# A change to a kernel

A Trainium2 kernel in raw Bass. Each change is traced through the code before it is run; then its result is given, and at the end why.

## The inputs

From the reference program:

~~~python
kernel_name = 'mk_adj_preln_d2_adj_r2_7ee320'
~~~

The reference program's inputs, by name, type and shape:

~~~text
x: float32 [8192, 128]
adj: float32 [8192, 8192]
L0_gnn_W: float32 [128, 128]
L0_gnn_b: float32 [128]
L1_gnn_gcn_w: float32 [128, 128]
L1_gnn_gcn_b: float32 [128]
L1_gnn_ln_g: float32 [128]
L1_gnn_ln_b: float32 [128]
L1_gnn_w_in: float32 [128, 512]
L1_gnn_conv_w: float32 [256, 4]
L1_gnn_conv_b: float32 [256]
L1_gnn_w_xp: float32 [256, 40]
L1_gnn_w_dt: float32 [8, 256]
L1_gnn_b_dt: float32 [256]
L1_gnn_A_log: float32 [256, 16]
L1_gnn_D_skip: float32 [256]
L1_gnn_w_out: float32 [256, 128]
~~~

## The kernel

This version passes the check below. Parts that the changes do not touch are left out, as marked.

~~~python
from contextlib import ExitStack
import concourse.bass as bass
from concourse import mybir
P = 128
N = 8192
F = 128
DI = 256
DS = 16
RANK = 8
HALVES = DI // P
# ... lines 11 to 25 stand in the diff
KP = 3 * NBC
KD = KP + RANK
CONV = 4
# ... lines 29 to 35 stand in the diff
def pass_a_order(i):
    lower, upper = list(range(BPS * i)), list(range(BPS * (i + 1), NB))
    total, products = len(lower) + len(upper), len(lower)
    return [(lower if (n + 1) * products // total > n * products // total else upper).pop(0) for n in range(total)]
# ... lines 40 to 45 stand in the diff
    loads += [("C", i, s) for i in range(NS) for s in range(BPS * (i + 1))]
    load_at = {key: q for q, key in enumerate(loads)}
    adds_at, blocks_at = {}, {}
    adds = blocks = 0
    for i in range(NS):
        for n, s in enumerate(pass_a_order(i)):
            adds += n > 0
            adds_at[load_at["A", i, s]] = adds + (n == 0)
            if s < BPS * i:
                blocks += 1
                blocks_at[load_at["A", i, s]] = blocks
# ... lines 57 to 76 stand in the diff
        if n == 5 and 0 <= k - 1 < NCH:
# ... lines 78 to 82 left out
    misc_at = {key: m for m, key in enumerate(misc)}
    with ExitStack() as ctx:
        def sb(name, shape, dt=F32):
            return ctx.enter_context(nc.sbuf_tensor(name, shape, dt))
        def sem(name):
            return ctx.enter_context(nc.semaphore(name))
        ring = sb("ring", [P, RING, BLOCK])
# ... lines 90 to 103 stand in the diff
        top[0] = after_xs
        s0 = work(STRIP)
        pre = work(STRIP)
        x1 = [work(STRIP) for _ in range(2)]
        l1_stage = work(STRIP)
        top[0] = 0
        def work2(*dims):
            size = 1
            for d in dims:
                size *= d
            v = work(size)
# ... lines 115 to 122 stand in the diff
        cv = work2(HALVES, T)
        u = [work2(HALVES, T) for _ in range(2)]
        sz = [work2(HALVES, T) for _ in range(2)]
        bcv = work2(T)
        dt = [work2(HALVES, T) for _ in range(2)]
        w = [work2(HALVES, T) for _ in range(2)]
# ... lines 129 to 135 stand in the diff
        ident = sb("ident", [P, P])
        pick = sb("pick", [KP, NBC], BF16)
        ones = sb("ones", [P, 1])
        w0t_sb = sb("w0t_sb", [P, F])
        b0_sb = sb("b0_sb", [P, F])
        gw_sb = sb("gw_sb", [P, F])
        gb_sb = sb("gb_sb", [P, F])
        ln_sb = sb("ln_sb", [P, 2])
        w_in_sb = sb("w_in_sb", [P, 2 * DI])
        conv_sb = sb("conv_sb", [P, HALVES, CONV])
        cols_sb = sb("cols_sb", [P, 3, HALVES])
# ... lines 147 to 151 left out
        dcol = sb("dcol", [P, N // P])
# ... lines 153 to 158 left out
        ps = ctx.enter_context(nc.psum_tensor("ps", [P, 8, MM], F32))
        acc0 = [ps[:, 0:2, :], ps[:, 2:4, :]]
        ps_deg = ps[:, 4, 0:TPS]
        acc1 = ps[:, 4:6, :]
        ps_w = ps[:, 6:8, :]
# ... lines 164 to 171 stand in the diff
        xs_in = [sem(f"xs_in{i}") for i in range(2)]
# ... lines 173 to 176 left out
        blocks_done = sem("blocks_done")
        diag_done = sem("diag_done")
# ... lines 179 to 182 left out
        normed = sem("normed")
        h0_ready = sem("h0_ready")
        part_ready = sem("part_ready")
        layer0_sum = sem("layer0_sum")
        s0_ready = sem("s0_ready")
        w_done = sem("w_done")
        x1_ready = sem("x1_ready")
# ... lines 190 to 196 stand in the diff
        act_step = sem("act_step")
        conv_done = sem("conv_done")
        u_ready = sem("u_ready")
        sz_ready = sem("sz_ready")
        parts_ready = sem("parts_ready")
        ex_ready = sem("ex_ready")
        w1_ready = sem("w1_ready")
# ... lines 204 to 211 stand in the diff
        state_saved = sem("state_saved")
        mult_done = sem("mult_done")
# ... lines 214 to 222 left out
        def tile_of(h, t):
            return h[:, t * F:(t + 1) * F]
        def rows(v, n):
# ... lines 226 to 231 stand in the diff
            (ident[:, :], ident_in), (w0t_sb[:, :], w0t), (b0_sb[:, :], b0.to_broadcast([P, F])),
            (gw_sb[:, :], gcn_w), (gb_sb[:, :], gcn_b.to_broadcast([P, F])),
            (ln_sb[:, 0:1], ln_g), (ln_sb[:, 1:2], ln_b), (w_in_sb[:, :], w_in),
# ... lines 235 to 240 left out
        def _(sp):
            def load(q):
                _, i, s = loads[q]
                old = q - RING
                if old >= 0:
                    if old in adds_at:
# ... lines 247 to 252 stand in the diff
                for s in pass_a_order(i):
                    load(load_at["A", i, s])
                for b in range(BPS):
                    if i:
                        sp.wait_ge(adds_done, adds_per_strip * i)
# ... lines 258 to 266 stand in the diff
            nc.gpsimd.memset(minus_half[:, :], -0.5).then_inc(consts_done, 1)
# ... lines 268 to 278 left out
            for g in range(FIRST_SLOT, LAST_SLOT):
# ... lines 280 to 282 left out
                if 0 <= k < NCH:
                    buf = hs[g % HSB]
# ... lines 285 to 292 stand in the diff
                        even = hs[(g - 1) % HSB]
                        nc.gpsimd.tensor_tensor(even, even, buf, ALU.add).then_inc(pair_done, 1)
        @block.vector
        def _(dve):
            steps = [0]
            def step(ins):
                steps[0] += 1
                ins.then_inc(dve_step, 1)
                dve.wait_ge(dve_step, steps[0])
            powers = [0]
            def norm_stats(tiles):
                n = len(tiles)
                for t, v in enumerate(tiles):
                    ins = nc.vector.bn_stats(stats[:, t, :], v)
                step(ins)
                for t in range(n):
                    ins = nc.vector.bn_aggr(mv[:, t, :], stats[:, t, :])
                step(ins)
                powers[0] += 1
                nc.vector.tensor_scalar(base[:, 0:n], mv[:, 0:n, 1], LN_EPS, None, ALU.add).then_inc(base_ready, 1)
            def norm_bias(n):
                dve.wait_ge(pow_done, powers[0])
                nc.vector.scalar_tensor_tensor(nmr[:, 0:n], mv[:, 0:n, 0], -1.0, rstd[:, 0:n],
                                               ALU.mult, ALU.mult).then_inc(norm_ready, 1)
# ... lines 317 to 325 left out
            for i in range(NS):
                order = [("ring", load_at["A", i, s]) for s in pass_a_order(i)] + [("diag", b) for b in range(BPS)]
                def arrived(where):
                    kind, q = where
                    if kind == "ring":
                        dve.wait_ge(ring_in[q % RING], 16 * (q // RING + 1))
                        return ring[:, q % RING, :]
                    dve.wait_ge(diag_in[q], 16 * (i + 1))
                    return diag[:, q, :]
# ... lines 335 to 352 left out
                nc.vector.tensor_scalar(base[:, :], ps_deg, DEG_EPS, None, ALU.add).then_inc(base_ready, 1)
                dve.wait_ge(pow_done, powers[0])
                deg = dcol[:, i * TPS:(i + 1) * TPS]
                nc.vector.tensor_copy(deg, rstd[:, :]).then_inc(norm_ready, 1)
                dve.wait_ge(norm_ready, powers[0])
# ... lines 358 to 389 stand in the diff
                    dve.wait_ge(b_ready, g + 1)
# ... lines 391 to 396 left out
                    if k:
                        dve.wait_ge(state_saved, g - DS + 1)
                    if g // 2 >= HSB // 2:
                        dve.wait_ge(nsum_done, g // 2 - HSB // 2 + 1)
# ... lines 401 to 415 stand in the diff
                        dve.wait_ge(misc_full, misc_at["out", qk - 1] + 1)
                    for h in range(HALVES):
                        ins = nc.vector.scalar_tensor_tensor(yg[:, h, :], u[qk % 2][:, h, :], cols_sb[:, 2, h:h + 1],
                                                             y_ps[:, h, :], ALU.mult, ALU.add)
                    ins.then_inc(y_free, 1)
                    dve.wait_ge(y_free, qk + 1)
                    nc.vector.tensor_tensor(yg, yg, sz[qk % 2], ALU.mult).then_inc(yg_ready, 1)
                if n == 4 and pk < NCH:
# ... lines 424 to 430 stand in the diff
                    dve.wait_ge(normed, NORM_C + pk)
                    norm_stats([gbuf[:, t, :] for t in range(CT)])
                if n == 5 and pk < NCH:
                    norm_bias(CT)
# ... lines 435 to 441 stand in the diff
                    xc = xcp[pk % 2][:, h, :]
                    if pk:
# ... lines 444 to 451 left out
                    for tap in range(1, CONV):
                        ins = nc.vector.scalar_tensor_tensor(acc, xc[:, 1 + tap:1 + tap + T],
# ... lines 454 to 457 left out
                if n == 12 and pk < NCH:
# ... lines 459 to 464 stand in the diff
                    step(ins)
                    third = slice(2 * NBC, 3 * NBC)
                    step(nc.vector.tensor_tensor(bcv[third, :], bcv[third, :], pb[third, :], ALU.subtract))
                    nc.vector.tensor_copy(pb[third, :], bcv[third, :]).then_inc(parts_ready, 1)
# ... lines 469 to 482 left out
        def _(pe):
            def arrived(q):
                pe.wait_ge(ring_in[q % RING], 16 * (q // RING + 1))
                return ring[:, q % RING, :]
            def product(acc, h, s, blk, start, stop, todo=None):
                for a in range(JT):
                    for c in range(STRIP // MM):
                        last = nc.tensor.matmul(acc[:, c, :], tile_of(h, JT * s + a),
                                                blk[:, a * STRIP + c * MM:a * STRIP + (c + 1) * MM],
# ... lines 492 to 507 stand in the diff
                for t in range(TPS):
                    for a in range(JT):
                        last = nc.tensor.matmul(ps_deg[:, t:t + 1],
# ... lines 511 to 526 stand in the diff
                    src = s0
                for t in range(TPS):
                    last = nc.tensor.matmul(ps_w[:, t // CT, t % CT * F:(t % CT + 1) * F],
                                            src[:, t * P:(t + 1) * P], w0t_sb[:, :], start=True, stop=True)
# ... lines 531 to 566 stand in the diff
                    q = load_at["C", i, s]
                    blk = arrived(q) if (a, c) == (0, 0) else ring[:, q % RING, :]
                    if (s, a, c) == (0, 0, 0):
                        pe.wait_ge(normed, NORM_C)
# ... lines 571 to 575 left out
                    if (a, c) == (JT - 1, STRIP // MM - 1):
# ... lines 577 to 584 stand in the diff
                pk, qk = k + 1, k - 1
                if 0 <= g + 1 < NCH * DS:
# ... lines 587 to 589 left out
                        pe.wait_ge(dbu_done, g)
# ... lines 591 to 600 stand in the diff
                    first = G % (DS // 2) == 0
                    if first and G:
                        pe.wait_ge(y_free, G // (DS // 2))
# ... lines 604 to 608 left out
                    last.then_inc(nsum_done, 1)
# ... lines 610 to 624 stand in the diff
                                                    wo_sb[:, h, :], start=h == 0, stop=h == HALVES - 1)
                    last.then_inc(misc_full, 1)
# ... lines 627 to 645 stand in the diff
                        last.then_inc(misc_full, 1)
# ... lines 647 to 653 stand in the diff
        @block.scalar
        def _(act):
            for dst, src in weight_loads:
                act.dma_start(dst, src).then_inc(weights_in, 16)
            def load_xs(n, i):
                act.dma_start(xs[n % 2], x[:, i * STRIP:(i + 1) * STRIP]).then_inc(xs_in[n % 2], 16)
            def normalise(src, dst, n, func):
                for t in range(n):
                    last = nc.scalar.activation(dst[t], src[t], func, bias=nmr[:, t:t + 1], scale=rstd[:, t:t + 1])
                last.then_inc(normed, 1)
            load_xs(0, 0)
            load_xs(1, 1)
            act.wait_ge(weights_in, 16 * n_weights)
# ... lines 667 to 673 stand in the diff
                          [tile_of(h0, i * TPS + t) for t in range(TPS)], TPS, ACT.Relu)
                act.wait_ge(normed, i + 1)
                m = i + 2
                load_xs(m, m if m < NS else 2 * NS - 1 - m)
# ... lines 678 to 691 stand in the diff
                normalise([tile_of(x1[n % 2], t) for t in range(TPS)],
                          [tile_of(h1, i * TPS + t) for t in range(TPS)], TPS, ACT.Relu)
# ... lines 694 to 701 stand in the diff
                act.wait_ge(x1_out[b], 16 * NS // 2)
            act.wait_ge(l1_out, 16 * (NS - 1))
            act.wait_ge(w_done, NS)
            act.wait_ge(normed, NORM_C)
            for g in range(FIRST_SLOT, LAST_SLOT):
                k, n = divmod(g, DS)
# ... lines 708 to 717 stand in the diff
                        act.wait_ge(scan_done, 2 * g)
                    for h in range(HALVES):
# ... lines 720 to 738 stand in the diff
                        act.wait_ge(norm_ready, 3 * NS + pk + 1)
# ... lines 740 to 764 stand in the diff
                        act.wait_ge(act_step, pk + 1)
                        nc.scalar.activation(ex, ex, ACT.Exp, scale=-1.0).then_inc(ex_ready, 1)
                    if n == 13:
                        act.wait_ge(w1_ready, pk + 1)
                        nc.scalar.activation(w1, w1, ACT.Ln).then_inc(log_ready, 1)
                if n == 6 and 0 <= qk < NCH:
                    act.wait_ge(misc_free, misc_at["out", qk] + 1)
                    act.dma_start(rows(out[:, qk * T:(qk + 1) * T], CT), x1t[qk % 2]).then_inc(out_done[qk % 2], 16)
            for b in range(2):
                act.wait_ge(out_done[b], 16 * NCH // 2)
# ... lines 775 to 814 left out
~~~

## The check

Each version is built for the chip and then run in the instruction-level simulator with its race detector on. The run must end, and the outputs must be finite and agree with the reference within bounds. A version can fail by a data race, a semaphore race, a deadlock, NaN or inf, wrong values, a read of memory that it has not written, or a refusal by the build. The simulator fills memory that was never written with NaN and refuses most reads of bytes that still belong to an earlier tile.

## Change 1, to the kernel above

~~~diff
--- before.py
+++ after.py
@@ -11,15 +11,16 @@
 STRIP = 1024
 NS = N // STRIP
 TPS = STRIP // P
-BJ = 512
+BJ = 256
 JT = BJ // P
 NB = N // BJ
 BPS = STRIP // BJ
 BLOCK = JT * STRIP
 MM = 512
-RING = 4
+RING = 7
 T = 512
 NCH = N // T
+ARENA = 26 * STRIP
 CPS = STRIP // T
 CT = T // P
 NBC = 2 * DS
@@ -29,7 +30,9 @@
 LN_EPS = 1e-5
 DEG_EPS = 1e-9
 HSB = 4
+AHEAD = 4
 F32 = mybir.dt.float32
+F32R = mybir.dt.float32r
 BF16 = mybir.dt.bfloat16
 ALU = mybir.AluOpType
 ACT = mybir.ActivationFunctionType
@@ -40,6 +43,8 @@
 def build(nc, adj, x, w0t, b0, gcn_w, gcn_b, ln_g, ln_b, w_in, conv_w, conv_b, w_x, w_dt, b_dt, a_log, d_skip,
           w_out, ident_in, out):
     x1_dram = nc.dram_tensor("x1_scratch", (P, N // P * F), F32, kind="Internal").ap()
+    lower0_dram = nc.dram_tensor("lower0_scratch", (P, N), F32, kind="Internal").ap()
+    c_dram = nc.dram_tensor("c_scratch", (NCH, DS * T), F32, kind="Internal").ap()
     upper1_dram = nc.dram_tensor("upper1_scratch", (P, N), F32, kind="Internal").ap()
     loads = [("A", i, s) for i in range(NS) for s in pass_a_order(i)]
     loads += [("B", i, s) for i in reversed(range(NS)) for s in reversed(range(BPS * (i + 1), NB))]
@@ -57,20 +62,32 @@
         adds += BPS
     adds_per_strip = NB - 1
     assert adds == NS * adds_per_strip
+    pieces_at = {}
+    pieces = 0
     for q, (phase, _, _) in enumerate(loads):
-        if phase != "A":
+        if phase == "B":
+            pieces += JT
+            pieces_at[q] = pieces
+        if phase == "C":
             blocks += 1
             blocks_at[q] = blocks
     FIRST_SLOT, LAST_SLOT = -DS, NCH * DS + 8
-    products = {g: [] for g in range(FIRST_SLOT - 1, LAST_SLOT)}
-    for i in range(NS):
-        mms = [(i, s, a, h) for s in range(BPS * (i + 1)) for a in range(JT) for h in range(STRIP // MM)]
-        if i == 0:
-            products[FIRST_SLOT - 1] += mms
-            continue
-        start, end = DS * (CPS * i - 3) + 4, DS * (CPS * i - 1) + 2
-        for n, mm in enumerate(mms):
-            products[start + n * (end - start) // len(mms)].append(mm)
+    slots = list(range(FIRST_SLOT - 1, LAST_SLOT))
+    products = {g: [] for g in slots}
+    mms = [[(i, s, a, c) for s in range(BPS * (i + 1)) for a in range(JT) for c in range(STRIP // MM)]
+           for i in range(NS)]
+    products[FIRST_SLOT - 1] = mms[0]
+    handover = {0: FIRST_SLOT + 2}
+    start, end = FIRST_SLOT + 2, DS * (CPS * (NS - 1) - 1) + 2
+    total, n = sum(len(m) for m in mms[1:]), 0
+    for i in range(1, NS):
+        for mm in mms[i]:
+            products[max(start + n * (end - start) // total, handover[i - 1])].append(mm)
+            n += 1
+        handover[i] = min(start + n * (end - start) // total + 1, end)
+        assert handover[i] <= DS * (CPS * i - 1) + 2
+        assert i < 2 or handover[i] > DS * (CPS * (i - 1) - 2) + 4
+    block_end = {load_at["C", i, s]: g for g in slots for i, s, _, _ in products[g]}
     misc = []
     for g in range(FIRST_SLOT, LAST_SLOT):
         k, n = divmod(g, DS)
@@ -90,14 +107,18 @@
         diag_h1 = sb("diag_h1", [P, BPS * BLOCK])
         diag = diag_h1[:, :].rearrange("p (b c) -> p b c", b=BPS)
         h1 = diag_h1[:, 0:N]
-        arena = sb("arena", [P, 3 * N])
+        arena_offset = nc.sbuf_base
+        arena = sb("arena", [P, ARENA])
         h0 = arena[:, 0:N]
-        part = arena[:, N:2 * N]
-        top = [2 * N]
+        adj_parts = nc.alloc_sbuf_tensor_at("adj_parts", [P, 2, 2, STRIP], F32R, offset=arena_offset + 4 * N)
+        h_parts = nc.alloc_sbuf_tensor_at("h_parts", [P, 2, 2, 2, JT * F], F32R,
+                                          offset=arena_offset + 4 * (N + 4 * STRIP))
+        top = [N + 4 * STRIP + 8 * JT * F]
         def work(cols):
             top[0] += cols
-            assert top[0] <= 3 * N
+            assert top[0] <= ARENA
             return arena[:, top[0] - cols:top[0]]
+        l0_sums = [work(STRIP) for _ in range(2)]
         xs = [work(STRIP) for _ in range(2)]
         after_xs = top[0]
         rowacc = work(BLOCK)
@@ -115,8 +136,7 @@
             if len(dims) == 2:
                 v = v.rearrange("p (a b) -> p a b", a=dims[0])
             return v
-        s1 = work2(STRIP)
-        l1_part = s1
+        s1 = [work2(STRIP) for _ in range(2)]
         gbuf = work2(CT, F)
         h_t = work2(T)
         xcp = [work2(HALVES, T + CONV) for _ in range(2)]
@@ -129,7 +149,7 @@
         da = [work2(HALVES, T) for _ in range(2)]
         dbu = work2(HALVES, T)
         hs = [work2(HALVES, T) for _ in range(HSB)]
-        csb = [work2(T) for _ in range(2)]
+        csb = [work2(2, T) for _ in range(2)]
         yg = work2(HALVES, T)
         x1t = [work2(CT, F) for _ in range(2)]
         parts = [sb(f"parts{i}", [KP, T], BF16) for i in range(2)]
@@ -164,8 +184,7 @@
         acc_c = ps[:, 2:4, :]
         y_ps = ps[:, 0:2, :]
         b_ps = [ps[:, 4, :], ps[:, 5, :]]
-        c_ps = ps[:, 6, :]
-        m_ps = ps[:, 7, :]
+        misc_ps = [ps[:, 6, :], ps[:, 7, :]]
         weights_in = sem("weights_in")
         ring_in = [sem(f"ring_in{i}") for i in range(RING)]
         diag_in = [sem(f"diag_in{i}") for i in range(BPS)]
@@ -190,7 +209,14 @@
         x1_out = [sem(f"x1_out{i}") for i in range(2)]
         l1_staged = sem("l1_staged")
         l1_out = sem("l1_out")
-        l1_back = sem("l1_back")
+        l1_back = [sem(f"l1_back{i}") for i in range(2)]
+        l0_out = [sem(f"l0_out{i}") for i in range(2)]
+        l0_back = [sem(f"l0_back{i}") for i in range(2)]
+        hi_ready = sem("hi_ready")
+        lo_ready = sem("lo_ready")
+        h_hi_ready = sem("h_hi_ready")
+        h_lo_ready = sem("h_lo_ready")
+        pieces_done = sem("pieces_done")
         s1_ready = sem("s1_ready")
         misc_full = sem("misc_full")
         misc_free = sem("misc_free")
@@ -204,8 +230,8 @@
         log_ready = sem("log_ready")
         dt_ready = sem("dt_ready")
         b_ready = sem("b_ready")
-        c_ready = sem("c_ready")
-        c_copied = sem("c_copied")
+        c_out = sem("c_out")
+        c_in = [sem(f"c_in{i}") for i in range(2)]
         da_ready = sem("da_ready")
         dbu_done = sem("dbu_done")
         scan_done = sem("scan_done")
@@ -226,6 +252,8 @@
             return v.rearrange("p (t f) -> p t f", t=n)
         def halves(v):
             return v.rearrange("p (h c) -> p h c", c=MM)
+        def misc_of(kind, k):
+            return misc_ps[misc_at[kind, k] % 2]
         def evacuated(eng, kind, k):
             eng.wait_ge(misc_free, misc_at[kind, k] + 1)
         weight_loads = [
@@ -247,6 +275,8 @@
                         sp.wait_ge(adds_done, adds_at[old])
                     if old in blocks_at:
                         sp.wait_ge(blocks_done, blocks_at[old])
+                    if old in pieces_at:
+                        sp.wait_ge(lo_ready, pieces_at[old])
                     sp.wait_ge(ring_in[q % RING], 16 * (q // RING))
                 sp.dma_start(ring[:, q % RING, :], adj[s, i]).then_inc(ring_in[q % RING], 16)
             for i in range(NS):
@@ -258,9 +288,24 @@
                         sp.wait_ge(diag_done, i)
                         sp.wait_ge(diag_in[b], 16 * i)
                     sp.dma_start(diag[:, b, :], adj[BPS * i + b, i]).then_inc(diag_in[b], 16)
-            for q, (phase, _, _) in enumerate(loads):
-                if phase != "A":
+            first_c = load_at["C", 0, 0]
+            for q in range(load_at["B", NS - 2, NB - 1], first_c):
+                load(q)
+            q = first_c
+            for g in slots:
+                pair = (g + 2) // 2
+                if g % 2 == 0 and 0 <= pair < NCH * DS // 2:
+                    k, n = divmod(2 * pair, DS)
+                    sp.wait_ge(c_out, 16 * (k + 1))
+                    if pair >= 2:
+                        sp.wait_ge(mult_done, 2 * pair - 2)
+                        sp.wait_ge(c_in[pair % 2], 16 * (pair // 2))
+                    sp.dma_start(csb[pair % 2], c_dram[k:k + 1, n * T:(n + 2) * T].rearrange("a (n t) -> a n t", n=2)
+                                 .to_broadcast([P, 2, T])).then_inc(c_in[pair % 2], 16)
+                while q < len(loads) and block_end.get(q - RING, g) <= g:
                     load(q)
+                    q += 1
+            assert q == len(loads)
         @block.gpsimd
         def _(pool):
             nc.gpsimd.memset(ones[:, :], 1.0).then_inc(consts_done, 1)
@@ -285,8 +330,8 @@
                     pool.wait_ge(scan_done, 2 * (g + 1))
                     nc.gpsimd.tensor_copy(state[:, :, n:n + 1], buf[:, :, T - 1:T]).then_inc(state_saved, 1)
                     pool.wait_ge(state_saved, g + 1)
-                    pool.wait_ge(c_copied, g + 1)
-                    nc.gpsimd.tensor_tensor(buf, buf, csb[g % 2].unsqueeze(1).to_broadcast([P, HALVES, T]),
+                    pool.wait_ge(c_in[g // 2 % 2], 16 * (g // 4 + 1))
+                    nc.gpsimd.tensor_tensor(buf, buf, csb[g // 2 % 2][:, g % 2:g % 2 + 1, :].to_broadcast([P, HALVES, T]),
                                             ALU.mult).then_inc(mult_done, 1)
                     if n % 2:
                         pool.wait_ge(mult_done, g + 1)
@@ -358,32 +403,74 @@
                 hv = rows(h0[:, i * STRIP:(i + 1) * STRIP], TPS)
                 nc.vector.tensor_tensor(hv, hv, deg.unsqueeze(2).to_broadcast([P, TPS, F]),
                                         ALU.mult).then_inc(h0_ready, 1)
-            for n, i in enumerate(reversed(range(NS))):
-                mine = part[:, i * STRIP:(i + 1) * STRIP]
-                if n == 0:
-                    dve.wait_ge(part_ready, NS)
-                else:
+            def low_part(r, q, a):
+                buf, blk = r % 2, r // JT
+                if a == 0:
+                    s = loads[q][2]
+                    dve.wait_ge(h_hi_ready, 2 * (blk + 1))
+                    for layer, h in enumerate((h0, h1)):
+                        nc.vector.tensor_tensor(h_parts[:, blk % 2, layer, 1, :],
+                                                h[:, JT * s * F:JT * (s + 1) * F],
+                                                h_parts[:, blk % 2, layer, 0, :].bitcast(F32), ALU.subtract)\
+                            .then_inc(h_lo_ready, 1)
+                dve.wait_ge(hi_ready, r + 1)
+                nc.vector.tensor_tensor(adj_parts[:, buf, 1, :], ring[:, q % RING, a * STRIP:(a + 1) * STRIP],
+                                        adj_parts[:, buf, 0, :].bitcast(F32), ALU.subtract).then_inc(lo_ready, 1)
+            def complete(n, stage):
+                i = NS - 1 - n
+                if stage == 0 and n:
                     dve.wait_ge(layer0_sum, n)
+                    dve.wait_ge(l0_back[n % 2], 16 * (n // 2 + 1))
                     dve.wait_ge(w_done, n)
-                    nc.vector.tensor_tensor(halves(s0), acc0[i % 2], halves(mine), ALU.add).then_inc(s0_ready, 1)
-                dve.wait_ge(w_done, n + 1)
-                deg = dcol[:, i * TPS:(i + 1) * TPS].unsqueeze(2).to_broadcast([P, TPS, F])
-                pv = rows(pre, TPS)
-                step(nc.vector.tensor_tensor(pv, ps_w.rearrange("p b (t f) -> p (b t) f", f=F), deg, ALU.mult))
-                step(nc.vector.tensor_tensor(pv, pv, b0_sb[:, :].unsqueeze(1).to_broadcast([P, TPS, F]), ALU.add))
-                dve.wait_ge(xs_in[n % 2], 16 * (NS // 2 + n // 2 + 1))
-                if n >= 2:
-                    dve.wait_ge(x1_out[n % 2], 16 * (n // 2))
-                if n:
-                    dve.wait_ge(normed, NS + n)
-                nc.vector.scalar_tensor_tensor(x1[n % 2], pre, 0.0, xs[n % 2], ALU.max, ALU.add)\
-                    .then_inc(x1_ready, 1)
-                dve.wait_ge(x1_ready, n + 1)
-                norm_stats([tile_of(x1[n % 2], t) for t in range(TPS)])
-                norm_bias(TPS)
+                    nc.vector.tensor_tensor(halves(s0), acc0[i % 2], halves(l0_sums[n % 2]), ALU.add)\
+                        .then_inc(s0_ready, 1)
+                if stage == 1:
+                    dve.wait_ge(w_done, n + 1)
+                    deg = dcol[:, i * TPS:(i + 1) * TPS].unsqueeze(2).to_broadcast([P, TPS, F])
+                    pv = rows(pre, TPS)
+                    step(nc.vector.tensor_tensor(pv, ps_w.rearrange("p b (t f) -> p (b t) f", f=F), deg, ALU.mult))
+                    step(nc.vector.tensor_tensor(pv, pv, b0_sb[:, :].unsqueeze(1).to_broadcast([P, TPS, F]),
+                                                 ALU.add))
+                    dve.wait_ge(xs_in[n % 2], 16 * (NS // 2 + n // 2 + 1))
+                    if n >= 2:
+                        dve.wait_ge(x1_out[n % 2], 16 * (n // 2))
+                    if n:
+                        dve.wait_ge(normed, NS + n)
+                    nc.vector.scalar_tensor_tensor(x1[n % 2], pre, 0.0, xs[n % 2], ALU.max, ALU.add)\
+                        .then_inc(x1_ready, 1)
+                    dve.wait_ge(x1_ready, n + 1)
+                if stage == 3:
+                    norm_stats([tile_of(x1[n % 2], t) for t in range(TPS)])
+                if stage == 4:
+                    norm_bias(TPS)
+            for stage in range(5):
+                complete(0, stage)
+            r = 0
+            for n, i in enumerate(reversed(range(NS - 1))):
+                strip_pieces = [(load_at["B", i, s], a) for s in reversed(range(BPS * (i + 1), NB)) for a in range(JT)]
+                for m, (q, a) in enumerate(strip_pieces):
+                    if r >= 2:
+                        dve.wait_ge(pieces_done, r - 1)
+                    low_part(r, q, a)
+                    r += 1
+                    if n:
+                        complete(n, m)
+            for stage in range(5):
+                complete(NS - 1, stage)
             for g in range(FIRST_SLOT, LAST_SLOT):
                 k, n = divmod(g, DS)
                 pk, qk = k + 1, k - 1
+                for i in range(NS):
+                    if handover[i] != g:
+                        continue
+                    dve.wait_ge(blocks_done, blocks_at[load_at["C", i, BPS * (i + 1) - 1]])
+                    if i < NS - 1:
+                        dve.wait_ge(l1_back[i % 2], 16 * (i // 2 + 1))
+                        nc.vector.tensor_tensor(halves(s1[i % 2]), acc_c, halves(s1[i % 2]), ALU.add)\
+                            .then_inc(s1_ready, 1)
+                    else:
+                        dve.wait_ge(misc_full, misc_at["gcn", CPS * (i - 1) - 1] + 1)
+                        nc.vector.tensor_copy(halves(s1[i % 2]), acc_c).then_inc(s1_ready, 1)
                 if 0 <= k < NCH:
                     if n == 0:
                         dve.wait_ge(dt_ready, 2 * (k + 1))
@@ -401,15 +488,6 @@
                     for h in range(HALVES):
                         nc.vector.tensor_tensor_scan(hs[g % HSB][:, h, :], da[g % 2][:, h, :], dbu[:, h, :],
                                                      state[:, h, n:n + 1], ALU.mult, ALU.add).then_inc(scan_done, 1)
-                if n == 2 and pk < NCH and pk % CPS == 0:
-                    i = pk // CPS
-                    dve.wait_ge(blocks_done, blocks_at[load_at["C", i, BPS * (i + 1) - 1]])
-                    if i < NS - 1:
-                        dve.wait_ge(l1_back, 16 * (i + 1))
-                        nc.vector.tensor_tensor(halves(s1), acc_c, halves(l1_part), ALU.add).then_inc(s1_ready, 1)
-                    else:
-                        dve.wait_ge(misc_full, misc_at["gcn", pk - 1] + 1)
-                        nc.vector.tensor_copy(halves(s1), acc_c).then_inc(s1_ready, 1)
                 if n == 3 and 0 <= qk < NCH:
                     dve.wait_ge(nsum_done, DS // 2 * (qk + 1))
                     if qk:
@@ -424,7 +502,7 @@
                     dve.wait_ge(misc_full, misc_at["gcn", pk] + 1)
                     if pk:
                         dve.wait_ge(misc_full, misc_at["tr", pk - 1] + 1)
-                    nc.vector.tensor_tensor(gbuf, rows(m_ps, CT), gb_sb[:, :].unsqueeze(1).to_broadcast([P, CT, F]),
+                    nc.vector.tensor_tensor(gbuf, rows(misc_of("gcn", pk), CT), gb_sb[:, :].unsqueeze(1).to_broadcast([P, CT, F]),
                                             ALU.add).then_inc(misc_free, 1)
                     dve.wait_ge(misc_free, misc_at["gcn", pk] + 1)
                     step(nc.vector.tensor_scalar(gbuf, gbuf, 0.0, None, ALU.max))
@@ -435,7 +513,7 @@
                 if n == 5 and 0 <= qk < NCH:
                     dve.wait_ge(misc_full, misc_at["out", qk] + 1)
                     dve.wait_ge(x1t_in[qk % 2], 16 * (qk // 2 + 1))
-                    nc.vector.tensor_tensor(x1t[qk % 2], rows(m_ps, CT), x1t[qk % 2], ALU.add)\
+                    nc.vector.tensor_tensor(x1t[qk % 2], rows(misc_of("out", qk), CT), x1t[qk % 2], ALU.add)\
                         .then_inc(misc_free, 1)
                 if n in (8, 9) and pk < NCH:
                     h = n - 8
@@ -459,6 +537,7 @@
                     pb = parts[pk % 2]
                     evacuated(dve, "dbc", pk)
                     step(nc.vector.tensor_copy(pb[:, :], bcv[0:KP, :]))
+                    dve.wait_ge(c_out, 16 * (pk + 1))
                     step(nc.vector.tensor_tensor(bcv[0:KP, :], bcv[0:KP, :], pb[:, :], ALU.subtract))
                     for r in (1, 2):
                         ins = nc.vector.tensor_copy(pb[r * NBC:(r + 1) * NBC, :], bcv[r * NBC:(r + 1) * NBC, :])
@@ -492,16 +571,22 @@
                                                 start=start and a == 0, stop=stop and a == JT - 1)
                 return last
             pe.wait_ge(consts_done, 3)
+            def diagonal(i):
+                pe.wait_ge(h0_ready, i + 1)
+                for b in range(BPS):
+                    pe.wait_ge(diag_in[b], 16 * (i + 1))
+                    last = product(acc0[i % 2], h0, BPS * i + b, diag[:, b, :], i == 0 and b == 0, b == BPS - 1)
+                last.then_inc(diag_done, 1)
             for i in range(NS):
+                lower = [s for s in pass_a_order(i) if s < BPS * i]
                 if i >= 2:
                     pe.wait_ge(part_ready, i - 1)
-                first = True
-                for s in pass_a_order(i):
-                    if s < BPS * i:
-                        pe.wait_ge(h0_ready, s // BPS + 1)
-                        product(acc0[i % 2], h0, s, arrived(load_at["A", i, s]), first, False)\
-                            .then_inc(blocks_done, 1)
-                        first = False
+                for n, s in enumerate(lower):
+                    if n == min(AHEAD, len(lower) - BPS):
+                        diagonal(i - 1)
+                    pe.wait_ge(h0_ready, s // BPS + 1)
+                    product(acc0[i % 2], h0, s, arrived(load_at["A", i, s]), n == 0, False)\
+                        .then_inc(blocks_done, 1)
                 pe.wait_ge(adds_done, adds_per_strip * (i + 1))
                 if i:
                     pe.wait_ge(h0_ready, i)
@@ -511,16 +596,11 @@
                                                 rowacc[:, a * STRIP + t * P:a * STRIP + (t + 1) * P], ones[:, :],
                                                 start=a == 0, stop=a == JT - 1)
                 last.then_inc(fold_done, 1)
-                pe.wait_ge(h0_ready, i + 1)
-                for b in range(BPS):
-                    pe.wait_ge(diag_in[b], 16 * (i + 1))
-                    last = product(acc0[i % 2], h0, BPS * i + b, diag[:, b, :], first, b == BPS - 1)
-                    first = False
-                last.then_inc(diag_done, 1)
+            diagonal(NS - 1)
             def through_w(n, i):
                 if n == 0:
-                    pe.wait_ge(part_ready, NS)
-                    src = part[:, i * STRIP:(i + 1) * STRIP]
+                    pe.wait_ge(l0_back[0], 16)
+                    src = l0_sums[0]
                 else:
                     pe.wait_ge(s0_ready, n)
                     pe.wait_ge(x1_ready, n)
@@ -531,36 +611,37 @@
                 last.then_inc(w_done, 1)
             pe.wait_ge(weights_in, 16 * n_weights)
             through_w(0, NS - 1)
+            def split_product(acc, r, a, layer, start, stop):
+                buf, blk = r % 2, r // JT
+                for adj_part, h_part in ((0, 0), (0, 1), (1, 0)):
+                    if adj_part:
+                        pe.wait_ge(lo_ready, r + 1)
+                    for c in range(STRIP // MM):
+                        last = nc.tensor.matmul(
+                            acc[:, c, :], h_parts[:, blk % 2, layer, h_part, a * F:(a + 1) * F],
+                            adj_parts[:, buf, adj_part, c * MM:(c + 1) * MM],
+                            start=start and (adj_part, h_part) == (0, 0), stop=stop and adj_part == 1)
+                return last
+            r = 0
             for n, i in enumerate(reversed(range(NS - 1))):
-                blocks = list(reversed(range(BPS * (i + 1), NB)))
-                jobs = []
-                for m, s in enumerate(blocks):
-                    jobs.append((0, s))
+                strip_pieces = [(s, a) for s in reversed(range(BPS * (i + 1), NB)) for a in range(JT)]
+                if n < 2:
+                    pe.wait_ge(part_ready, NS)
+                else:
+                    pe.wait_ge(s0_ready, n - 1)
+                for m, (s, a) in enumerate(strip_pieces):
+                    start, stop = m == 0, m == len(strip_pieces) - 1
+                    pe.wait_ge(hi_ready, r + 1)
+                    pe.wait_ge(h_lo_ready, 2 * (r // JT + 1))
+                    last = split_product(acc0[i % 2], r, a, 0, start, stop)
+                    if stop:
+                        last.then_inc(layer0_sum, 1)
+                    if start and n:
+                        pe.wait_ge(l1_staged, n)
+                    split_product(acc1, r, a, 1, start, stop).then_inc(pieces_done, 1)
+                    r += 1
                     if m == 0 and n:
-                        jobs.append(("w", None))
-                    if m < len(blocks) - BPS:
-                        jobs.append((1, s))
-                jobs += [(1, s) for s in blocks[-BPS:]]
-                for layer, s in jobs:
-                    if layer == "w":
                         through_w(n, i + 1)
-                        continue
-                    q = load_at["B", i, s]
-                    blk = arrived(q)
-                    if layer == 0:
-                        if s == blocks[0]:
-                            if n < 2:
-                                pe.wait_ge(part_ready, NS)
-                            else:
-                                pe.wait_ge(s0_ready, n - 1)
-                        last = product(acc0[i % 2], h0, s, blk, s == blocks[0], s == blocks[-1])
-                        if s == blocks[-1]:
-                            last.then_inc(layer0_sum, 1)
-                    else:
-                        pe.wait_ge(normed, NS + NS - s // BPS)
-                        if s == blocks[0] and n:
-                            pe.wait_ge(l1_staged, n)
-                        product(acc1, h1, s, blk, s == blocks[0], s == blocks[-1]).then_inc(blocks_done, 1)
             through_w(NS - 1, 0)
             def c_products(mms):
                 for i, s, a, c in mms:
@@ -577,8 +658,9 @@
                         last.then_inc(blocks_done, 1)
             def use_misc(key):
                 m = misc_at[key]
-                if m:
-                    pe.wait_ge(misc_free, m)
+                if m >= 2:
+                    pe.wait_ge(misc_free, m - 1)
+                return misc_ps[m % 2]
             c_products(products[FIRST_SLOT - 1])
             for g in range(FIRST_SLOT, LAST_SLOT):
                 k, n = divmod(g, DS)
@@ -591,10 +673,6 @@
                     pv = parts[kk % 2]
                     nc.tensor.matmul(b_ps[(g + 1) % 2], pick[:, nn:nn + 1].to_broadcast([KP, P]), pv[:, :],
                                      start=True, stop=True).then_inc(b_ready, 1)
-                    if g + 1:
-                        pe.wait_ge(c_copied, g + 1)
-                    nc.tensor.matmul(c_ps, pick[:, DS + nn:DS + nn + 1].to_broadcast([KP, P]), pv[:, :],
-                                     start=True, stop=True).then_inc(c_ready, 1)
                 G, odd = divmod(g - 4, 2)
                 if not odd and 0 <= G < NCH * DS // 2:
                     pe.wait_ge(pair_done, G + 1)
@@ -610,15 +688,15 @@
                 if pk < NCH:
                     if n == 3:
                         pe.wait_ge(s1_ready, pk // CPS + 1)
-                        use_misc(("gcn", pk))
+                        m_ps = use_misc(("gcn", pk))
                         for t in range(CT):
                             c = pk % CPS * T + t * P
-                            last = nc.tensor.matmul(m_ps[:, t * F:(t + 1) * F], s1[:, c:c + P], gw_sb[:, :],
+                            last = nc.tensor.matmul(m_ps[:, t * F:(t + 1) * F], s1[pk // CPS % 2][:, c:c + P], gw_sb[:, :],
                                                     start=True, stop=True)
                         last.then_inc(misc_full, 1)
                 if n == 5 and 0 <= qk < NCH:
                     pe.wait_ge(yg_ready, qk + 1)
-                    use_misc(("out", qk))
+                    m_ps = use_misc(("out", qk))
                     for t in range(CT):
                         for h in range(HALVES):
                             last = nc.tensor.matmul(m_ps[:, t * F:(t + 1) * F], yg[:, h, t * P:(t + 1) * P],
@@ -627,19 +705,19 @@
                 if pk < NCH:
                     if n == 6:
                         pe.wait_ge(normed, NORM_C + pk + 1)
-                        use_misc(("tr", pk))
+                        m_ps = use_misc(("tr", pk))
                         for t in range(CT):
                             last = nc.tensor.transpose(m_ps[:, t * P:(t + 1) * P], gbuf[:, t, :], ident[:, :])
                         last.then_inc(misc_full, 1)
                     if 7 <= n <= 10:
                         c = n - 7
                         evacuated(pe, "tr", pk)
-                        use_misc((f"xz{c}", pk))
+                        m_ps = use_misc((f"xz{c}", pk))
                         nc.tensor.matmul(m_ps, w_in_sb[:, c * P:(c + 1) * P], h_t, start=True, stop=True)\
                             .then_inc(misc_full, 1)
                     if n == 11:
                         pe.wait_ge(u_ready, pk + 1)
-                        use_misc(("dbc", pk))
+                        m_ps = use_misc(("dbc", pk))
                         for h in range(HALVES):
                             last = nc.tensor.matmul(m_ps[0:KD, :], wx_sb[:, h, :], u[pk % 2][:, h, :],
                                                     start=h == 0, stop=h == HALVES - 1)
@@ -647,7 +725,7 @@
                     if n == 12:
                         for h in range(HALVES):
                             evacuated(pe, "dbc", pk)
-                            use_misc((f"dt{h}", pk))
+                            m_ps = use_misc((f"dt{h}", pk))
                             nc.tensor.matmul(m_ps, wdt_sb[KP:KD, h * P:(h + 1) * P], bcv[KP:KD, :],
                                              start=True, stop=True).then_inc(misc_full, 1)
                 c_products(products[g])
@@ -667,7 +745,11 @@
             nc.scalar.activation(a_sb[:, :, :], a_sb[:, :, :], ACT.Exp).then_inc(a_done, 1)
             def move_part(i):
                 act.wait_ge(diag_done, i + 1)
-                nc.scalar.activation(halves(part[:, i * STRIP:(i + 1) * STRIP]), acc0[i % 2], ACT.Copy).then_inc(part_ready, 1)
+                if i >= 2:
+                    act.wait_ge(l0_out[i % 2], 16 * (i // 2))
+                nc.scalar.activation(halves(l0_sums[i % 2]), acc0[i % 2], ACT.Copy).then_inc(part_ready, 1)
+                act.wait_ge(part_ready, i + 1)
+                act.dma_start(lower0_dram[:, i * STRIP:(i + 1) * STRIP], l0_sums[i % 2]).then_inc(l0_out[i % 2], 16)
             for i in range(NS):
                 act.wait_ge(norm_ready, 2 * i + 1)
                 normalise([tile_of(xs[i % 2], t) for t in range(TPS)],
@@ -678,14 +760,29 @@
                 if i:
                     move_part(i - 1)
             move_part(NS - 1)
-            for n, i in enumerate(reversed(range(NS))):
-                if n:
-                    act.wait_ge(blocks_done, blocks_at[load_at["B", i, BPS * (i + 1)]])
-                    if n > 1:
-                        act.wait_ge(l1_out, 16 * (n - 1))
-                    nc.scalar.activation(halves(l1_stage), acc1, ACT.Copy).then_inc(l1_staged, 1)
-                    act.wait_ge(l1_staged, n)
-                    act.dma_start(upper1_dram[:, i * STRIP:(i + 1) * STRIP], l1_stage).then_inc(l1_out, 16)
+            def load_l0(n):
+                i = NS - 1 - n
+                act.dma_start(l0_sums[n % 2], lower0_dram[:, i * STRIP:(i + 1) * STRIP]).then_inc(l0_back[n % 2], 16)
+            for b in range(2):
+                act.wait_ge(l0_out[b], 16 * NS // 2)
+            for n in range(2):
+                load_l0(n)
+            def high_part(r, q, a):
+                buf, blk = r % 2, r // JT
+                if r >= 2:
+                    act.wait_ge(pieces_done, r - 1)
+                if a == 0:
+                    s = loads[q][2]
+                    for layer, h in enumerate((h0, h1)):
+                        if layer:
+                            act.wait_ge(normed, NS + NS - s // BPS)
+                        nc.scalar.activation(h_parts[:, blk % 2, layer, 0, :], h[:, JT * s * F:JT * (s + 1) * F],
+                                             ACT.Copy).then_inc(h_hi_ready, 1)
+                    act.wait_ge(ring_in[q % RING], 16 * (q // RING + 1))
+                nc.scalar.activation(adj_parts[:, buf, 0, :], ring[:, q % RING, a * STRIP:(a + 1) * STRIP],
+                                     ACT.Copy).then_inc(hi_ready, 1)
+            def layer1_input(n):
+                i = NS - 1 - n
                 act.wait_ge(norm_ready, 2 * NS + n + 1)
                 if n == 0:
                     act.wait_ge(diag_done, NS)
@@ -694,8 +791,32 @@
                 act.dma_start(x1_dram[:, i * STRIP:(i + 1) * STRIP], x1[n % 2]).then_inc(x1_out[n % 2], 16)
                 m = n + 2
                 if m < NS:
-                    act.wait_ge(x1_ready, n + 1)
                     load_xs(m, NS - 1 - m)
+                    if n:
+                        act.wait_ge(s0_ready, n)
+                    else:
+                        act.wait_ge(w_done, 1)
+                    load_l0(m)
+            def move_layer1(n, i):
+                act.wait_ge(pieces_done, pieces_at[load_at["B", i, BPS * (i + 1)]])
+                if n:
+                    act.wait_ge(l1_out, 16 * n)
+                nc.scalar.activation(halves(l1_stage), acc1, ACT.Copy).then_inc(l1_staged, 1)
+                act.wait_ge(l1_staged, n + 1)
+                act.dma_start(upper1_dram[:, i * STRIP:(i + 1) * STRIP], l1_stage).then_inc(l1_out, 16)
+            layer1_input(0)
+            r = 0
+            for n, i in enumerate(reversed(range(NS - 1))):
+                strip_pieces = [(load_at["B", i, s], a) for s in reversed(range(BPS * (i + 1), NB)) for a in range(JT)]
+                for m, (q, a) in enumerate(strip_pieces):
+                    high_part(r, q, a)
+                    r += 1
+                    if n and m == 0:
+                        move_layer1(n - 1, i + 1)
+                    if n and m == 5:
+                        layer1_input(n)
+            move_layer1(NS - 2, 0)
+            layer1_input(NS - 1)
             def load_x1t(k):
                 act.dma_start(x1t[k % 2], rows(x1_dram[:, k * T:(k + 1) * T], CT)).then_inc(x1t_in[k % 2], 16)
             for b in range(2):
@@ -708,10 +829,6 @@
                 pk, qk = k + 1, k - 1
                 if 0 <= g + 1 < NCH * DS:
                     kk, nn = divmod(g + 1, DS)
-                    act.wait_ge(c_ready, g + 2)
-                    if g + 1 >= 2:
-                        act.wait_ge(mult_done, g)
-                    nc.scalar.activation(csb[(g + 1) % 2], c_ps, ACT.Copy).then_inc(c_copied, 1)
                     if nn == 0:
                         act.wait_ge(dt_ready, 2 * kk + 1)
                     if g + 1 >= 2:
@@ -720,19 +837,21 @@
                         last = nc.scalar.activation(da[(g + 1) % 2][:, h, :], dt[kk % 2][:, h, :], ACT.Exp,
                                                     scale=a_sb[:, h, nn:nn + 1])
                     last.then_inc(da_ready, 1)
-                if n == 0 and pk < NCH and pk % CPS == 0 and pk // CPS < NS - 1:
-                    i = pk // CPS
-                    if pk:
-                        act.wait_ge(misc_full, misc_at["gcn", pk - 1] + 1)
-                    act.dma_start(l1_part, upper1_dram[:, i * STRIP:(i + 1) * STRIP]).then_inc(l1_back, 16)
+                for i in range(NS - 1):
+                    if max(handover[i] - 2, FIRST_SLOT) == g:
+                        if i >= 2:
+                            act.wait_ge(misc_full, misc_at["gcn", CPS * (i - 1) - 1] + 1)
+                        act.dma_start(s1[i % 2], upper1_dram[:, i * STRIP:(i + 1) * STRIP])\
+                            .then_inc(l1_back[i % 2], 16)
                 if n == 1 and 0 <= k < NCH:
                     if k >= 2:
                         act.wait_ge(out_done[k % 2], 16 * (k // 2))
                     load_x1t(k)
                 ex, w1 = w[pk % 2], dt[pk % 2]
                 if pk < NCH:
-                    def evacuate(key, dst, src, **more):
+                    def evacuate(key, dst, **more):
                         act.wait_ge(misc_full, misc_at[key] + 1)
+                        src = misc_of(*key)[0:dst.shape[0], :]
                         nc.scalar.activation(dst, src, ACT.Identity if more else ACT.Copy, **more)\
                             .then_inc(misc_free, 1)
                     if n == 5:
@@ -740,25 +859,28 @@
                         g4 = [gbuf[:, t, :] for t in range(CT)]
                         normalise(g4, g4, CT, ACT.Identity)
                     if n == 6:
-                        evacuate(("tr", pk), h_t, m_ps, scale=ln_sb[:, 0:1], bias=ln_sb[:, 1:2])
+                        evacuate(("tr", pk), h_t, scale=ln_sb[:, 0:1], bias=ln_sb[:, 1:2])
                     if n in (7, 8):
                         if pk >= 2:
                             act.wait_ge(conv_done, HALVES * pk)
-                        evacuate((f"xz{n - 7}", pk), xcp[pk % 2][:, n - 7, CONV:CONV + T], m_ps)
+                        evacuate((f"xz{n - 7}", pk), xcp[pk % 2][:, n - 7, CONV:CONV + T])
                     if n in (9, 10):
                         if pk >= 2:
                             act.wait_ge(yg_ready, pk - 1)
-                        evacuate((f"xz{n - 7}", pk), sz[pk % 2][:, n - 9, :], m_ps)
+                        evacuate((f"xz{n - 7}", pk), sz[pk % 2][:, n - 9, :])
                     if n == 10:
                         act.wait_ge(conv_done, HALVES * (pk + 1))
                         nc.scalar.activation(u[pk % 2], cv, ACT.Silu).then_inc(u_ready, 1)
                         evacuated(act, "xz3", pk)
                         nc.scalar.activation(sz[pk % 2], sz[pk % 2], ACT.Silu).then_inc(sz_ready, 1)
                     if n == 11:
-                        evacuate(("dbc", pk), bcv[0:KD, :], m_ps[0:KD, :])
+                        evacuate(("dbc", pk), bcv[0:KD, :])
+                        evacuated(act, "dbc", pk)
+                        act.dma_start(c_dram[pk:pk + 1, :].rearrange("a (n t) -> (a n) t", n=DS), bcv[DS:2 * DS, :])\
+                            .then_inc(c_out, 16)
                     if n == 12:
                         for h in range(HALVES):
-                            evacuate((f"dt{h}", pk), cv[:, h, :], m_ps, bias=cols_sb[:, 1, h:h + 1],
+                            evacuate((f"dt{h}", pk), cv[:, h, :], bias=cols_sb[:, 1, h:h + 1],
                                      scale=1.0)
                         evacuated(act, "dt1", pk)
                         nc.scalar.activation(ex, cv, ACT.Abs).then_inc(act_step, 1)
~~~

### Trace

1. Hunks in order.
- Constants: BJ 512→256, so JT=2, BPS=4, NB=32, BLOCK=2048. RING 7, ARENA 26·1024. DRAM scratch is added for layer-0 sums and C.
- Tables: `pieces_at` for phase B, a new `products`/`handover` schedule, `block_end`.
- Arena: `adj_parts` and `h_parts` (F32R) at fixed offsets, `l0_sums` in place of `part`, two `s1`, `csb` holding two rows.
- PSUM: banks 6 and 7 both become misc banks. `c_ready`/`c_copied` go; `c_out`, `c_in`, `pieces_done`, `hi_ready`, `lo_ready` and others come.
- SP: `lo_ready` wait, slot-wise C loads. Pool reads DMA-filled `csb`.
- DVE: `low_part`, staged `complete`, handover, `misc_of`, a `c_out` wait.
- PE: delayed `diagonal`, `split_product`, `use_misc` two deep.
- ACT: `move_part` to DRAM, `high_part`, `layer1_input`, `move_layer1`, `c_dram` write.

2. Space. The ring goes from 65536 to 57344 bytes, the arena from 98304 to 106496, `diag_h1` stays 32768: net zero. Phase A/B arena: 8192+4096+2048=14336, +2048 `l0_sums`, +2048 `xs`=18432, then five strips give 23552. Phase C: 2048+512+512+2064+1024+2048+2048+512+2048+2048+2048+1024+4096+2048+1024+1024=26128, at most 26624. Both fit.

3. Can the delayed diagonal deadlock or clear a sum? For i=1, min(4, 0)=0, so `diagonal(0)` runs first. For i=2 it runs at n=4, before the blocks of strip 1. For i=7 it runs at n=4 of 28. SP loads the strip i-1 diagonals before any ring block of strip i, so the data does not depend on the delayed work. The interleaved groups use banks 0-1 and 2-3. Start is n==0, or i==0 and b==0, once per group. `part_ready` i-1 guards reuse of the pair.

4. `move_part`: `l0_sums[i%2]` is rewritten after `l0_out[i % 2]` reaches 16*(i//2). The reloads wait for both at 64. `load_l0(m)` overwrites the buffer read by strip n of the same parity, behind `s0_ready` n, or `w_done` 1 for n=0.

5. Phase B buffers. `high_part` r waits `pieces_done` r-1, so piece r-2, last user of `adj_parts` r%2, is finished. At r=4 (blk 2) it waits for 3, which covers pieces 0 and 1 of blk 0. DVE waits the same count and `hi_ready`. PE waits `hi_ready`, `h_lo_ready` and `lo_ready`. Ring reuse waits `lo_ready` at 2 per block, and `low_part` follows `hi_ready`, so both readers are done.

6. Does phase B lock up? In loop n=1, ACT does high piece 0, then `move_layer1(0, 6)`, needing pieces_done 8, all from loop 0. PE finishes piece 0 after l1_staged 1, then `through_w(1, 6)` needs s0_ready 1 from DVE stage 0, which follows low piece 0. Stage 4 is at m=4 and ACT's `layer1_input` at m=5. Strip 6 of h1 is first needed at piece 8. The final trip, n=6, has 56 pieces and the tail calls finish strip 0. No cycle. The removed `x1_ready` wait before `load_xs` is covered: `norm_ready` comes after DVE's own x1_ready wait.

7. PSUM in phase B: acc0 alternates and is guarded by s0_ready n-1; acc1 by `l1_staged`; `ps_w` by x1_ready. The split operands are F32R on both sides and written as F32R by ACT and DVE. hi·hi, hi·lo and lo·hi are all summed, so precision is no concern.

8. C rows: ACT waits `evacuated(act, "dbc", pk)` before the DMA. DVE waits `c_out` before overwriting bcv. Pair 2 reuses `csb[0]` after mult_done 2, slots 0 and 1. Slot 4 waits c_in[0] at 32, matching pairs 0 and 2. SP at g=14 needs c_out 32, issued by ACT at slot 11, while the ring holds roughly eleven slots of products at 2.5 matmuls a slot. It closes.

9. `s1` reuse: the DMA for strip i waits for gcn 2i-3, the last reader of strip i-2. Handover's `blocks_done` wait and the assertions keep this in order.

10. The misc banks. Formerly item m waited misc_free ≥ m, so at most one item was outstanding. Now `pe.wait_ge(misc_free, m - 1)` lets two be outstanding, while `misc_free` is incremented by both DVE and ACT. Can two increments swap? PE order in a middle chunk is gcn (n=3), out (n=5), tr (n=6). Call out's index j and tr's j+1. The construction of `misc` is partly left out, but `use_misc` indexes it in issue order.

11. tr needs misc_free ≥ j, which only says gcn is freed. It also needs `normed`, from ACT after `norm_ready`. DVE gives `norm_ready` in slot 5 by `norm_bias(CT)`, before its own "out" add with `.then_inc(misc_free, 1)`. That add further waits for `x1t_in`. So PE may transpose and ACT may run `evacuate(("tr", pk), h_t, ...)` while the out add is pending; its increment takes misc_free from j to j+1.

12. Does another chain close this? ACT in slot 6 waits `scan_done` 2*g, the slot-5 scans, which DVE issues ahead of the out add. PE in slot 6 waits `dbu_done` g, also ahead. `pair_done` concerns older slots. Nothing printed orders the add before the tr evacuation.

13. Who is fooled? ACT at n==6, after evacuating tr: `act.wait_ge(misc_free, misc_at["out", qk] + 1)` wants j+1. ACT's own tr increment can satisfy it. Then `act.dma_start(rows(out...), x1t[qk % 2])` may read x1t before or while DVE adds. The bank itself is safe: xz0 waits `evacuated(pe, "tr", pk)` = j+2, which needs both. This opens for k=1 to 14.

14. Other neighbours: gcn and out are both freed by DVE; tr through dt1 are all freed by ACT. Only out→tr crosses engines with nothing between.

15. Space, deadlock, precision and the new buffers hold. The remaining fault is one counter fed by two unordered engines, with a wait either increment can meet. A semaphore race is expected as the first report, the x1t data race being its consequence.

Verdict before the run: it fails with a semaphore race (chance of passing: 17 in 100).

### Result

The version failed with a semaphore race.

~~~text
SemaphoreRace: Activation (I-18259) waits for semaphore $148 misc_free >= 20, which can be met by DVE (I-6501) (incremented it to 20) and also by Activation (I-18257) (incremented it to 21): on hardware the wait may pass after either.
~~~

## Trying a fix

Steps 10 to 13 already found this fault. In chunk `k` = 1, "out" has index 19 and "tr" 20, so Activation waits for `misc_free` >= 20, meant for DVE's add; Activation's own "tr" evacuation, reported at 21, can also meet it. PE must hold "tr" until "out" is freed.

~~~diff
--- before.py
+++ after.py
@@ -706,4 +706,6 @@
                     if n == 6:
                         pe.wait_ge(normed, NORM_C + pk + 1)
+                        if qk >= 0:
+                            evacuated(pe, "out", qk)
                         m_ps = use_misc(("tr", pk))
                         for t in range(CT):
~~~

PE now transposes only after DVE's out add, and Activation's tr increment follows through `misc_full`, so it is ordered after every increment that the wait counts. No cycle is apparent: the add needs the slot-5 matmuls, an `x1t` load issued a chunk earlier and `norm_bias`, already needed for `normed`. The dt1 to gcn crossing is ordered by `da_ready`. Both misc banks stay in use. The remaining risk is a fault in the large change that this report hid. Chance of passing: 84 in 100.

The patched version passed the check.

The run confirms a cure in the simulator; the patched version was not run on a chip. The patch gives up overlap of the transpose with out's add. "PE must hold" is too strong: Activation could instead wait for out before `evacuate(("tr", pk), ...)`, ordering its own increment later. Indices 19 and 20 rest on left-out lines building `misc`, though the message's count agrees. The order of the dt1 to gcn crossing also rests on left-out lines, DVE's wait for `da_ready` among them.

## Why change 1 failed

The deciding rule is this: an increment that a wait does not count, but that can help to meet it in place of a counted one, is safe only when ordered after the wait, or after the increments that the wait counted. Before the change `pe.wait_ge(misc_free, m)` gave that order. A chip could be harmed: by the code, the out DMA could read `x1t` before or during DVE's add, and the Trainium skill's architecture page says that engines run in parallel and synchronize only through semaphores. Wrong output was not shown by a run.

The trace in hindsight. Steps 10 to 13 decided it. The range k=1 to 14 recounts correctly, as do the 26128 columns, the 8 pieces of the first phase B loop, the 56 of the last, and 2.5 matmuls a slot.

Step 10 rested on the left-out building of `misc`; the printed count agrees with its assumed order. The patched version passes with the new arena, split products, C rows and `s1` handover unchanged, which settles the doubts of steps 2 to 9 for the simulator only.

To carry over. When a change lets more items be outstanding on one counter, list which engine frees each item. If two engines increment one counter, check whether the later item's increment can meet a wait meant for the earlier one.
